# A change to a kernel

A Trainium2 kernel in raw Bass. Each change is traced through the code before it is run; then its result is given, and at the end why.

## The inputs

From the reference program:

~~~python
kernel_name = 'mk_macaron_d1_jaxref_r8_b66e17'
~~~

The reference program's inputs, by name, type and shape:

~~~text
L0_attn_x: float32 [4, 512, 128]
L0_attn_ln1_g: float32 [128]
L0_attn_ln1_b: float32 [128]
L0_attn_wq: float32 [128, 128]
L0_attn_wk: float32 [128, 128]
L0_attn_wv: float32 [128, 128]
L0_attn_wo: float32 [128, 128]
L0_attn_ln2_g: float32 [128]
L0_attn_ln2_b: float32 [128]
L0_attn_w1: float32 [128, 512]
L0_attn_w2: float32 [512, 128]
L0_ffn_router_W: float32 [128, 8]
L0_ffn_router_b: float32 [8]
L0_ffn_W1: float32 [8, 128, 512]
L0_ffn_b1: float32 [8, 512]
L0_ffn_W2: float32 [8, 512, 128]
L0_ffn_b2: float32 [8, 128]
~~~

## The kernel

This version passes the check below. Parts that the changes do not touch are left out, as marked.

~~~python
import numpy as np
import concourse.bass as bass
from concourse import mybir
from contextlib import ExitStack
P = 128
D = 128
B = 4
S = 512
TOK = B * S
T = TOK // P
GT = S // P
NG = T // GT
NE = 8
F = 512
FC = F // P
H = 16
DH = D // H
LEVELS = 256
HALF = LEVELS // 2
NT = (TOK + NE * (P - 1)) // P
NV = NG * NE
TPE = TOK // P
UPTO = [(S * (g + 1) + NE * (P - 1)) // P for g in range(NG)]
# ... lines 24 to 26 left out
SURE = (TOK - S - NE * (P - 1) + P - 1) // P
CODES = NE * TPE + 1
MEAN_AT, RSTD_AT, TOK_AT, LG_AT = D, D + 1, D + 2, D + 4
PW = LG_AT + NE
FILL = CODES * P * PW // P
UNROLL = 8
RING = 4
FIRST = 3
LEAD = 4
AHEAD = UNROLL + 2
BY_ACT = 2
# ... lines 38 to 44 stand in the diff
    return ap.broadcast_to(list(shape))
def macaron_kernel(nc, x_d, g1_d, b1_d, wq_d, wk_d, wv_d, wo_d, g2_d, b2_d, w1_d, w2_d,
                   rw_d, rb_d, ew1_d, eb1_d, ew2_d, eb2_d, out_d):
    f32, bf16, f16 = mybir.dt.float32, mybir.dt.bfloat16, mybir.dt.float16
    i16, i32, u32 = mybir.dt.int16, mybir.dt.int32, mybir.dt.uint32
# ... lines 50 to 60 left out
    with ctx:
        def sb(name, shape, dt=f32):
            return ctx.enter_context(nc.sbuf_tensor(name, shape, dt))
        def sem(name):
            return ctx.enter_context(nc.semaphore(name))
        x = sb("x", [P, T, D])
        xi = sb("xi", [P, T, D])
        xn = sb("xn", [P, T, D])
        stat = sb("stat", [P, GT, 6])
# ... lines 70 to 77 left out
        w1 = sb("w1", [D, F])
        w2 = sb("w2", [P, FC, D])
        rw = sb("rw", [D, NE])
        rwc = sb("rwc", [D, NE])
        avg = sb("avg", [P, P])
        rb = sb("rb", [P, NE])
        gb = sb("gb", [D, 4])
        eb1r = sb("eb1r", [NE * FC, P])
        ew = sb("ew", [P, NE, EW])
        ident = sb("ident", [P, P])
        ones_bf = sb("ones_bf", [P, P], bf16)
        before = sb("before", [P, P], bf16)
# ... lines 90 to 104 left out
        xnT = sb("xnT", [D, T, P])
# ... lines 106 to 132 left out
        ewc_own = sb("ewc_own", [P, UNROLL, CW])
        xT = sb("xT", [D, RING, P])
        hT = sb("hT", [P, RING, F])
        ysb = sb("ysb", [P, NT, D])
        Yg = xnT
        pay = sb("pay", [P, T, PW])
# ... lines 139 to 148 left out
        h1T = sb("h1T", [D, 2, S])
        eqrq = sb("eqrq", [D, 2, 2, S])
        eq, rq = eqrq[:, 0, :, :], eqrq[:, 1, :, :]
        Xp = eqrq[:, :, :, :].rearrange("p a b s -> p (a b s)")[:, 0:UNROLL * PW].rearrange("p (u w) -> p u w", w=PW)
        phiq = sb("phiq", [D, 2, S])
        ek = sb("ek", [P, 2, GT, D])
        rk = sb("rk", [P, 2, GT, D])
        phik = sb("phik", [P, 2, GT, D])
        vx = sb("vx", [P, 2, GT, D + 1])
        KVm = sb("KVm", [P, 2, D + H])
        den = sb("den", [P, 2, GT, H])
# ... lines 160 to 169 stand in the diff
        rw_in = sem("rw_in")
        eb_in = sem("eb_in")
        w_in = sem("w_in")
        ew_in = sem("ew_in")
        const_ready = sem("const_ready")
        pool_chain = sem("pool_chain")
        dve_chain = sem("dve_chain")
# ... lines 177 to 180 left out
        stats_ready = sem("stats_ready")
# ... lines 182 to 185 left out
        xnT_ps = sem("xnT_ps")
        xnT_ready = sem("xnT_ready")
        logits_ps = sem("logits_ps")
# ... lines 189 to 237 left out
        attT_ready = sem("attT_ready")
        wo_ps = sem("wo_ps")
        x2_ready = sem("x2_ready")
        h2_ready = sem("h2_ready")
# ... lines 242 to 249 stand in the diff
        res_ready = sem("res_ready")
        fill_ready = sem("fill_ready")
        fill_done = sem("fill_done")
        b2_halved = sem("b2_halved")
        pay_ready = sem("pay_ready")
        rank1_ps = sem("rank1_ps")
        pos_ready = sem("pos_ready")
# ... lines 257 to 267 left out
        LN = [(kind, b) for kind in ("m0", "a", "l", "m1") for b in range(B)]
        LN_AT = {k: i + 1 for i, k in enumerate(LN)}
# ... lines 270 to 284 left out
            return UPTO[g] - (UPTO[g - 1] if g else 0)
        def wait_xn(eng, g):
            if g < BY_ACT:
                eng.wait_ge(xn_by_act, g + 1)
# ... lines 289 to 295 stand in the diff
        @block.sync
        def _(sp):
            for g in range(NG):
                sp.dma_start(x[:, g * GT:(g + 1) * GT, :], x_v[:, g * GT:(g + 1) * GT, :]).then_inc(x_in[g], 16)
# ... lines 300 to 307 left out
            attention_weights = [(wq[:, :], wq_d), (wkv[:, 0:D], wk_d), (wkv[:, D:2 * D], wv_d), (wo[:, :], wo_d),
                             (w1[:, :], w1_d), (w2[:, :, :], w2_d.rearrange("(c p) d -> p c d", p=P))]
            for j, v in enumerate((g1_d, b1_d, g2_d, b2_d)):
                sp.dma_start(gb[:, j:j + 1], v.rearrange("(d a) -> d a", a=1)).then_inc(w_in, 16)
            def load_weights(t, e):
                sp.dma_start(ewc[t.ahead], ew[:, bass.ds(e, 1), 0:CW].squeeze(1)).then_inc(ewc_in[t.ahead], 16)
            def store_slots(k):
                sp.dma_start(slot_scr_v[:, k, :], ysb[:, k, :]).then_inc(y_stored[group_of(k)], 16)
# ... lines 316 to 319 left out
            for k in range(NT):
# ... lines 321 to 327 left out
                if 0 <= k - UNROLL < len(attention_weights):
                    sp.dma_start(*attention_weights[k - UNROLL]).then_inc(w_in, 16)
# ... lines 330 to 356 left out
        def _(pool):
# ... lines 358 to 363 left out
            g.memset(ident[:, :], 0.0).then_inc(pool_chain, 1)
# ... lines 365 to 373 left out
            g.memset(add_step[:, 1:2], float(TPE)).then_inc(pool_chain, 1)
# ... lines 375 to 377 left out
            g.memset(mhalf[:, :, :], -0.5).then_inc(const_ready, 1)
            pool.wait_ge(pool_chain, chain[0])
            g.affine_select(out=ident[:, :], in_=ident[:, :], compare_op=ALU.not_equal, fill=1.0, base=0,
                            pattern=[[-1, P]], channel_multiplier=1).then_inc(const_ready, 1)
            g.iota(prefer[:, :], [[-1, NE]], base=NE, channel_multiplier=0,
                   allow_small_or_imprecise_dtypes=True).then_inc(const_ready, 1)
            g.affine_select(out=before[:, :], in_=before[:, :], compare_op=ALU.is_gt, fill=0.0, base=0,
                            pattern=[[1, P]], channel_multiplier=-1).then_inc(const_ready, 1)
# ... lines 386 to 389 left out
            g.iota(ecap[:, :], [[TOK, NE]], base=0, channel_multiplier=0,
                   allow_small_or_imprecise_dtypes=True).then_inc(const_ready, 1)
# ... lines 392 to 395 left out
            g.tensor_tensor(out=sel_end[:, :, :], in0=sel_end[:, :, :], in1=sel_gap[:, :, :], op=ALU.subtract
                            ).then_inc(const_ready, 1)
            link(where(sel_step[:, :, :], ALU.not_equal, -NE * (NG - 1), [[NE, NG], [-1, NE]], 1, -1.0))
            link(where(sel_step[:, :, 0:NE - 1], ALU.not_equal, -NE * NG - 1, [[NE, NG], [-1, NE - 1]], 1, 1.0))
            where(sel_step[:, :, NE - 1:NE], ALU.not_equal, -NE * (NG - 1), [[NE, NG], [0, 1]], 1, 1.0
                  ).then_inc(const_ready, 1)
            def normaliser(at):
                kind, n = LN[at]
                pool.wait_ge(stats_ready, at + 1)
                a, ts = at % 2, slice(n * GT, (n + 1) * GT)
                v = pay[:, ts, RSTD_AT:RSTD_AT + 1] if kind == "m1" else mv[:, ts, 1:2]
                g.tensor_scalar(vin[:, a, :, 0:1], v, 1.0, EPS, ALU.mult, ALU.add).then_inc(pool_chain, 1)
                chain[0] += 1
                if kind == "m1":
# ... lines 410 to 412 left out
                if kind == "l" or kind == "m0" and n < BY_ACT:
                    g.tensor_scalar(nmean[:, a, :, :], mv[:, ts, 0:1], -1.0, None, ALU.mult).then_inc(pool_chain, 1)
# ... lines 415 to 417 left out
                    g.tensor_tensor(out=shift[:, ts, 0:1], in0=rstd[:, ts, 0:1], in1=nmean[:, a, :, :],
                                    op=ALU.mult).then_inc(rstd_ready, 1)
# ... lines 420 to 425 left out
                g.tensor_scalar(vin[:, a, :, 1:2], v, 1.0 + EPS, EPS * EPS, ALU.mult, ALU.add).then_inc(pool_chain, 1)
                g.tensor_scalar(nmean[:, a, :, :], mv[:, ts, 0:1], -1.0, None, ALU.mult).then_inc(pool_chain, 1)
# ... lines 428 to 430 left out
                g.tensor_tensor(out=shift[:, ts, :], in0=rstd[:, ts, :], in1=bc(nmean[:, a, :, :], [P, GT, 2]),
                                op=ALU.mult).then_inc(rstd_ready, 1)
            pool.wait_ge(const_ready, 2)
            for at in range(NG):
                normaliser(at)
            for i in range(NG):
                at = where(last_e, ALU.not_equal, -(NE * (i + 1) - 1), [[0, 1]], 1, -float(TPE * (NE - 1)))
                if i + 1 < NG:
                    link(at)
            at.then_inc(const_ready, 1)
            g.iota(rowid[:, :], [[1, P]], base=0, channel_multiplier=0,
                   allow_small_or_imprecise_dtypes=True).then_inc(const_ready, 1)
            g.iota(tileid[:, :], [[1, NT]], base=0, channel_multiplier=0,
                   allow_small_or_imprecise_dtypes=True).then_inc(const_ready, 1)
            g.iota(token1[:, :], [[P, T]], base=1, channel_multiplier=1,
                   allow_small_or_imprecise_dtypes=True).then_inc(const_ready, 1)
            for m_, pat in ((bmask[:, :, :], [[-DH, H], [0, DH]]), (hmask[:, :], [[-DH, H]])):
                link(g.affine_select(out=m_, in_=m_, compare_op=ALU.is_ge, fill=0.0, base=0,
# ... lines 449 to 455 stand in the diff
            g.memset(pay[:, :, TOK_AT + 1:LG_AT], 0.0).then_inc(pay_ready, 1)
            g.iota(pay[:, :, TOK_AT:TOK_AT + 1].bitcast(i32).squeeze(2), [[P, T]], base=0, channel_multiplier=1
                   ).then_inc(pay_ready, 1)
            g.memset(vx[:, :, :, D:D + 1], 1.0).then_inc(ones_ready, 1)
            def move_rows():
# ... lines 461 to 467 left out
                link(g.tensor_scalar(eidf[:, :], code[:, :], 1.0 / TPE, 0.5 / TPE - 0.5, ALU.mult, ALU.add))
                link(g.tensor_scalar(eidf[:, :], eidf[:, :], MAGIC, MAGIC, ALU.add, ALU.subtract))
# ... lines 470 to 484 left out
            def residuals(b):
                pool.wait_ge(h2_ready, b + 1)
                g.tensor_tensor(out=xi[:, b * GT:(b + 1) * GT, :], in0=xi[:, b * GT:(b + 1) * GT, :],
                                in1=x[:, b * GT:(b + 1) * GT, :], op=ALU.add).then_inc(res_ready, 1)
            def scatter_rows(b, part=range(GT)):
                pool.wait_ge(pos_ready, b + 1)
                for j in part:
                    t = b * GT + j
                    g.indirect_dma_start(out=row_scr, out_offset=bass.IndirectOffsetOnAxis(ap=posu1[:, t:t + 1], axis=0),
                                         in_=pay[:, t, :], in_offset=None).then_inc(scattered[b], 16)
            def store_rows():
                for k in range(NT):
                    t = Tile(k)
                    pool.wait_ge(o_ready, k + 1)
                    g.indirect_dma_start(
                        out=out_rows, in_=ysb[:, k, :], in_offset=None, bounds_check=TOK - 1, oob_is_err=False,
# ... lines 501 to 505 left out
            normaliser(LN_AT["a", 0] - 1)
            bring_back(2)
            normaliser(LN_AT["a", 1] - 1)
            bring_back(3, range(GT // 2))
# ... lines 510 to 515 stand in the diff
            for b in range(B - 1):
                residuals(b)
            normaliser(LN_AT["m1", 0] - 1)
            residuals(B - 1)
            pool.wait_ge(fill_done, 16 * len(range(0, FILL, T * D)))
            for b in range(1, B):
                scatter_rows(b - 1, range(GT // 2))
                normaliser(LN_AT["m1", b] - 1)
                scatter_rows(b - 1, range(GT // 2, GT))
            scatter_rows(B - 1)
            store_rows()
        @block.scalar
        def _(act):
            A = nc.scalar.activation
# ... lines 530 to 535 stand in the diff
            def chances(k):
                t = Tile(k)
                act.wait_ge(xp_in[t.ahead], 16 * (1 + t.round))
                A(ex1[:, t.ahead, :], Xp[:, t.ahead, LG_AT:PW], ACT.Exp).then_inc(ex1_ready, 1)
            def experts(m):
                for k in range(NT):
                    t = Tile(k)
                    act.wait_ge(h_ps, m * NT + 1 + t.k)
                    for c in range(FC):
                        last = A(hT[:, t.slot, c * P:(c + 1) * P], bank[2 + t.parity][:, c * P:(c + 1) * P],
                                 ACT.Relu, bias=ewc[t.ahead][:, B1_AT + c:B1_AT + c + 1])
# ... lines 547 to 549 left out
            def renormalise(g):
                act.wait_ge(rstd_ready, LN_AT["m0", g])
                for t in range(g * GT, (g + 1) * GT):
                    last = A(xn[:, t, :], x[:, t, :], ACT.Identity, scale=rstd[:, t, 0:1], bias=shift[:, t, 0:1])
# ... lines 554 to 557 left out
            take_xn(0, 0)
            take_xn(0, 1)
            renormalise(0)
            take_xn(0, 2)
            take_xn(0, 3)
# ... lines 563 to 569 left out
            act.wait_ge(w_in, 16 * 10)
            act.wait_ge(ones_ready, 1)
            def norm1(b):
                act.wait_ge(h1T_ps, b + 1)
                A(h1T[:, b % 2, :], bank[0][:, :], ACT.Identity, scale=gb[:, 0:1], bias=gb[:, 1:2]
                  ).then_inc(h1T_ready, 1)
            def normal1(b):
                act.wait_ge(rstd_ready, LN_AT["a", b])
                for t in range(b * GT, (b + 1) * GT if b else GT // 2):
                    last = A(h1[:, b % 2, t % GT, :], x[:, t, :], ACT.Identity, scale=rstd[:, t, 1:2], bias=shift[:, t, 1:2])
                last.then_inc(h1_ready, 1)
            def attention_input(b):
                act.wait_ge(rstd_ready, LN_AT["a", b])
                for t in range(b * GT, (b + 1) * GT):
                    last = A(xi[:, t, :], x[:, t, :], ACT.Identity, scale=rstd[:, t, 0:1], bias=shift[:, t, 0:1])
                last.then_inc(xi_ready, 1)
            def take_kv(b):
                s = b % 2
                act.wait_ge(k_ps, b + 1)
                A(ek[:, s, :, :], bank[3][:, :].rearrange("p (t d) -> p t d", d=D), ACT.Exp)
                A(rk[:, s, :, :], bank[3][:, :].rearrange("p (t d) -> p t d", d=D), ACT.Relu).then_inc(k_out, 1)
                act.wait_ge(v_ps, b + 1)
                A(vx[:, s, :, 0:D], bank[4][:, :].rearrange("p (t d) -> p t d", d=D), ACT.Copy).then_inc(v_out, 1)
            def take_q(b):
                s = b % 2
                act.wait_ge(q_ps, b + 1)
                A(eq[:, s, :], bank[2][:, :], ACT.Exp)
                A(rq[:, s, :], bank[2][:, :], ACT.Relu).then_inc(q_out, 1)
            def normal2(b):
                act.wait_ge(rstd_ready, LN_AT["l", b])
                for t in range(b * GT, (b + 1) * GT):
# ... lines 601 to 615 stand in the diff
            normal1(1)
            take_q(0)
            for b in range(B):
                if b + 1 < B:
                    norm1(b + 1)
                if b == 0:
                    attention_input(0)
                if b + 1 < B:
                    if b + 2 < B:
                        normal1(b + 2)
                    take_kv(b + 1)
# ... lines 627 to 632 stand in the diff
                    take_q(b + 1)
                    attention_input(b + 1)
                if b + 2 == B:
# ... lines 636 to 653 stand in the diff
                act.wait_ge(scattered[g], 16 * GT)
            for k in range(SURE):
                load_rows(act, Tile(k), codes[k])
            act.wait_ge(scattered[NG - 1], 16 * GT)
# ... lines 658 to 661 left out
        def _(pe):
            mm = nc.tensor.matmul
            def keep_warm(n):
                for _ in range(n):
                    mm(bank[2][:, :], ones_bf[:, :], bc(ones_bf[:, :].unsqueeze(1), [P, 4, P]), start=True, stop=True)
            pe.wait_ge(const_ready, 2)
            keep_warm(WARM_START // 2)
            def turn_xn(m, g):
                if m == 0:
# ... lines 671 to 676 stand in the diff
                    t = g * GT + j
# ... lines 678 to 683 stand in the diff
                if m == 1 and g >= 1:
                    pe.wait_ge(pos_ready, g)
                at = 0 if m else g % 2 * GT
                for j in range(GT):
                    last = mm(bank[logits_bank(m, g)][:, (at + j) * NE:(at + j + 1) * NE], xnT[:, g * GT + j, :], rwc[:, :], start=True, stop=True)
                last.then_inc(logits_ps, 1)
            def ranks():
                R = bank[3]
                pe.wait_ge(oh_ready, picks(0))
                pe.wait_ge(const_ready, 4)
                mm(bank[5][:, 4:5], oh[:, :, :].rearrange("p t e -> p (t e)"), ones_bf[:, 0:1], start=True, stop=True
# ... lines 695 to 697 left out
                mm(R[:, NE:T * NE], ones_bf[:, :], spread(0), start=True, stop=False, skip_group_check=True)
                mm(R[:, 0:NE], before[:, :], oh[:, 0, :], start=False, stop=False, skip_group_check=True)
                mm(R[:, NE:T * NE], before[:, :], oh[:, 1:T, :], start=False, stop=False, skip_group_check=True)
                pe.wait_ge(hits_ready, 1)
                pe.wait_ge(sums_ready, 1)
                mm(bank[5][0:NV, 0:1], sums[:, :, :].rearrange("p g e -> p (g e)"), hits[:, :], start=True, stop=True
                   ).then_inc(counts_ps, 1)
                for t in range(1, T - 1):
                    last = mm(R[:, (t + 1) * NE:T * NE], ones_bf[:, :], spread(t),
                              start=False, stop=t == T - 2, skip_group_check=True)
                last.then_inc(rank_ps, 1)
            def tile_list():
                pe.wait_ge(tcol_ready, 1)
                mm(bank[5][0:NV, 2:3], sel_end[:, :, :].rearrange("v g e -> v (g e)"), tcol[:, :], start=True, stop=True)
                mm(bank[5][0:NV, 3:4], sel_step[:, :, :].rearrange("v g e -> v (g e)"), tcol[:, :], start=True, stop=True).then_inc(steps_ps, 1)
                keep_warm(2)
                pe.wait_ge(inv_ready, 1)
                mm(bank[6][:, 0:NT], ones_v[0:NV - 1, :], inv[0:NV - 1, :], start=True, stop=True).then_inc(code_ps, 1)
            def ranks1(b):
# ... lines 717 to 721 left out
                mm(R, ones_bf[0:1, :], ecapb[0:1, :, :], start=True, stop=False, skip_group_check=True)
                mm(R, before[:, :], oh[:, ts, :], start=False, stop=False, skip_group_check=True)
                if b >= 1:
                    pe.wait_ge(ohsum_ready, b)
                    mm(R, ones_bf[:, :], bc(ohsum[:, :].unsqueeze(1), [P, GT, NE]), start=False, stop=False,
                       skip_group_check=True)
                for j in range(GT - 1):
                    last = mm(R[:, (j + 1) * NE:GT * NE], ones_bf[:, :],
# ... lines 730 to 732 left out
            def tile_list1():
                first = NG - PARTS
                mm(bank[4][:, 4:5], oh[:, :, :].rearrange("p t e -> p (t e)"), ones_bf[:, 0:1], start=True, stop=True
                   ).then_inc(hits_ps, 1)
                keep_warm(1)
                pe.wait_ge(hits_ready, 2)
                mm(bank[4][0:NV1, 0:1], sums[:, 0:PARTS, :].rearrange("p g e -> p (g e)"), hits[:, :], start=True, stop=True
                   ).then_inc(counts_ps, 1)
                keep_warm(2)
                pe.wait_ge(tcol_ready, 2)
                mm(bank[4][0:NV1, 2:3], sel_end[0:NV1, first:NG, :].rearrange("v g e -> v (g e)"), tcol1[:, :],
                   start=True, stop=True)
                mm(bank[4][0:NV1, 3:4], sel_step[0:NV1, first:NG, :].rearrange("v g e -> v (g e)"), tcol1[:, :],
                   start=True, stop=True).then_inc(steps_ps, 1)
                keep_warm(2)
                pe.wait_ge(inv_ready, 2)
                mm(bank[6][:, 0:NT], ones_v[0:NV1 - 1, :], inv1[0:NV1 - 1, :], start=True, stop=True).then_inc(code_ps, 1)
            def sources():
                pe.wait_ge(inq_ready, 1)
                for t in range(T):
                    pe.wait_ge(inr_ready, t + 1)
                    last = mm(bank[4][:, 0:NT], inr[:, t, :], inq[:, t, :], start=t == 0, stop=t == T - 1)
                last.then_inc(src_ps, 1)
            def experts(m, e):
                def turn(k):
# ... lines 758 to 762 left out
                    nc.tensor.transpose(bank[t.parity][:, 0:P], Xg[:, t.ahead, :], ident[:, :]).then_inc(xg_T, 1)
# ... lines 764 to 789 left out
            turn_xn(0, 0)
            turn_xn(0, 1)
            pe.wait_ge(rw_in, 32)
            mm(bank[4][:, 0:NE], avg[:, :], rw[:, :], start=True, stop=True).then_inc(rwmean_ps, 1)
            for g in range(NG):
                keep_warm(2)
                if g + 2 < NG:
                    turn_xn(0, g + 2)
                logits(0, g)
            pe.wait_ge(eb_in, 16)
            nc.tensor.transpose(bank[7][:, 0:NE * FC], eb1r[:, :], ident[0:NE * FC, 0:NE * FC]).then_inc(eb1_T, 1)
            keep_warm(8)
            ranks()
            keep_warm(2)
            tile_list()
            keep_warm(WARM_ROUTE // 2)
            sources()
            keep_warm(WARM_GATHER // 2)
            pe.wait_ge(eid_ready, 1)
            e = load_list(pe, eid[0:1, 0:NT], NE - 1)
            keep_warm(2)
            pe.wait_ge(w2_in, 16 * NE)
            experts(0, e)
            pe.wait_ge(w_in, 16 * 10)
            keep_warm(6)
            def turn1(b):
# ... lines 816 to 818 left out
                for j in range(GT):
                    last = nc.tensor.transpose(bank[0][:, j * P:(j + 1) * P], h1[:, b % 2, j, :], ident[:, :])
                last.then_inc(h1T_ps, 1)
            def keys_values(b):
# ... lines 823 to 825 left out
                for bk, at, done in ((3, 0, k_ps), (4, D, v_ps)):
                    for j in range(GT):
                        last = mm(bank[bk][:, j * D:(j + 1) * D], h1T[:, b % 2, j * P:(j + 1) * P],
                                  wkv[:, at:at + D], start=True, stop=True)
                    last.then_inc(done, 1)
            def queries(b):
                if b >= 1:
                    pe.wait_ge(q_out, b)
                mm(bank[2][:, :], wq[:, :], h1T[:, b % 2, :], start=True, stop=True).then_inc(q_ps, 1)
            def sum_kv(b):
# ... lines 836 to 838 left out
                for j in range(GT):
                    last = mm(bank[5][:, 0:D + 1], phik[:, s, j, :], vx[:, s, j, :], start=j == 0, stop=j == GT - 1)
                last.then_inc(kvsum_ps, 1)
            def numerators(b):
# ... lines 843 to 847 left out
                for j in range(GT):
                    last = mm(bank[6 + j // 2][:, (j % 2) * (D + H):(j % 2 + 1) * (D + H)],
                              phiq[:, s, j * P:(j + 1) * P], KVm[:, s, :], start=True, stop=True)
                last.then_inc(num_ps, 1)
            def turn_att(b):
                pe.wait_ge(att_ready, b + 1)
                for j in range(GT):
                    last = nc.tensor.transpose(bank[1][:, j * P:(j + 1) * P], att[:, b % 2, j, :], ident[:, :])
                last.then_inc(attT_ps, 1)
            def project(b):
                pe.wait_ge(attT_ready, b + 1)
                for j in range(GT):
                    last = mm(bank[6][:, j * P:(j + 1) * P], attT[:, b % 2, j * P:(j + 1) * P], wo[:, :],
                              start=True, stop=True)
                last.then_inc(wo_ps, 1)
            def turn2(b):
                pe.wait_ge(h2_ready, b + 1)
                if b >= 1:
                    pe.wait_ge(h2T_ready, b)
                for j in range(GT):
                    last = nc.tensor.transpose(bank[0][:, j * P:(j + 1) * P], h1[:, b % 2, j, :], ident[:, :])
                last.then_inc(h2T_ps, 1)
            def up2(b, chunks=range(FC)):
# ... lines 871 to 893 stand in the diff
            for b in range(B):
                more = b + 1 < B
                sum_kv(b)
                if more:
# ... lines 898 to 901 left out
                else:
                    turn2(0)
                    up2(0, range(3))
                turn_att(b)
                if more:
                    queries(b + 1)
                else:
# ... lines 909 to 927 stand in the diff
            pe.wait_ge(list_ready, 1)
            e = load_list(pe, lists[0:1, 0, :], NE - 1)
            keep_warm(8)
            experts(1, e)
        @block.vector
        def _(dve):
            chain = [0]
            v = nc.vector
            def link(ins):
                chain[0] += 1
                ins.then_inc(dve_chain, 1)
                dve.wait_ge(dve_chain, chain[0])
            def later(ins):
                chain[0] += 1
                ins.then_inc(dve_chain, 1)
                return chain[0]
            def statistics(kind, n, src, at=mv):
                for j in range(GT):
                    last = v.bn_stats(stat[:, j, :], src[:, n * GT + j, :])
                link(last)
                for j in range(GT):
                    last = v.bn_aggr(at[:, n * GT + j, :], stat[:, j, :])
                last.then_inc(stats_ready, 1)
                dve.wait_ge(stats_ready, LN_AT[kind, n])
            def normalise(dst, src, n):
                for j in range(GT):
                    t = n * GT + j
                    last = v.tensor_scalar(dst(j), src[:, t, :], mv[:, t, 0:1], rstd[:, t, 0:1],
                                           ALU.subtract, ALU.mult)
                return last
            def pick(m, g, n=1):
                ts, nt = slice(g * GT, (g + n) * GT), n * GT
                lg_at = pay[:, ts, LG_AT:PW] if m else lg[:, ts, :]
                scale = pay[:, ts, RSTD_AT:RSTD_AT + 1] if m else rstd[:, ts, 0:1]
                dve.wait_ge(logits_ps, m * NG + g + n)
                dve.wait_ge(rstd_ready, LN_AT[f"m{m}", g + n - 1])
                link(v.tensor_tensor(out=lg_at,
                                     in0=bank[logits_bank(m, g)][:, 0:nt * NE].rearrange("p (t e) -> p t e", e=NE),
                                     in1=bc(scale, [P, nt, NE]), op=ALU.mult))
                link(v.tensor_tensor(out=lg_at, in0=lg_at,
                                     in1=bc(rb[:, :].unsqueeze(1), [P, nt, NE]), op=ALU.add))
                link(v.tensor_reduce(lmax[:, ts], lg_at, AX, ALU.max))
                v.tensor_tensor(out=lg_at, in0=lg_at, in1=bc(lmax[:, ts].unsqueeze(2), [P, nt, NE]),
                                op=ALU.subtract).then_inc(lg_ready, 1)
                dve.wait_ge(lg_ready, picks(m, g))
                if m == 0 and g == 0:
                    dve.wait_ge(const_ready, 3)
                link(v.scalar_tensor_tensor(out=key[:, ts, :], in0=lg_at, scalar=0.0,
                                            in1=bc(prefer[:, :].unsqueeze(1), [P, nt, NE]),
                                            op0=ALU.is_ge, op1=ALU.mult))
                link(v.tensor_reduce(kmax[:, ts], key[:, ts, :], AX, ALU.max))
                v.tensor_tensor(out=oh[:, ts, :], in0=key[:, ts, :], in1=bc(kmax[:, ts].unsqueeze(2), [P, nt, NE]),
                                op=ALU.is_equal).then_inc(oh_ready, 1)
            def gates():
                dve.wait_ge(ex_ready, 1)
                link(v.tensor_reduce(psum_e[:, :], ex[:, :, :], AX, ALU.add))
                link(v.reciprocal(gate[:, :], psum_e[:, :]))
                link(v.tensor_scalar(gate[:, :], gate[:, :], 0.5, None, ALU.mult))
            def row_hits(tiles):
                for t in tiles:
                    v.tensor_scalar(inr[:, t, :], rowid[:, :], rf[:, t:t + 1], token1[:, t:t + 1],
                                    ALU.is_equal, ALU.mult).then_inc(inr_ready, 1)
# ... lines 990 to 992 left out
            def route():
                dve.wait_ge(oh_ready, picks(0))
                dve.wait_ge(const_ready, 11)
# ... lines 996 to 998 left out
                link(v.tensor_scalar(tcol[:, :], bank[5][0:NV, 0:1], 1.0 / P, (P - 1.0) / P - 0.498046875,
                                     ALU.mult, ALU.add))
                v.tensor_scalar(tcol[:, :], tcol[:, :], MAGIC, MAGIC, ALU.add, ALU.subtract).then_inc(tcol_ready, 1)
                dve.wait_ge(rank_ps, 1)
                R = bank[3]
                link(v.tensor_tensor(out=v3[:, :, :], in0=R[:, 0:T * NE].rearrange("p (t e) -> p t e", e=NE),
                                     in1=bc(ecap[:, :].unsqueeze(1), [P, T, NE]), op=ALU.add))
                v3_done = later(v.tensor_tensor(out=v3[:, :, :], in0=v3[:, :, :], in1=oh[:, :, :], op=ALU.mult))
                dve.wait_ge(dve_chain, v3_done)
                link(v.tensor_reduce(pos[:, :], v3[:, :, :], AX, ALU.add))
                link(v.tensor_scalar(qf[:, :], pos[:, :], 1.0 / P, -0.498046875, ALU.mult, ALU.add))
# ... lines 1010 to 1012 left out
                dve.wait_ge(dve_chain, steps_done)
                v.tensor_scalar(inv[:, :], tileid[0:NV, :], steps[:, 0:1], steps[:, 1:2], ALU.is_ge, ALU.mult
                                ).then_inc(inv_ready, 1)
                dve.wait_ge(dve_chain, qf_done)
# ... lines 1017 to 1030 left out
                v.scalar_tensor_tensor(out=posu[:, :], in0=ktok[:, :], scalar=float(P), in1=rf[:, :],
                                       op0=ALU.mult, op1=ALU.add).then_inc(posu_ready, 1)
                gates()
            def place(b):
                ts = slice(b * GT, (b + 1) * GT)
                R = bank[5][:, GT * NE:2 * GT * NE].rearrange("p (t e) -> p t e", e=NE)
                dve.wait_ge(rank1_ps, b + 1)
                link(v.tensor_tensor(out=v3[:, ts, :], in0=R, in1=oh[:, ts, :], op=ALU.mult))
                with nc.allow_low_precision(reason="a sum of one whole number below 2 to the 14 and zeros"):
                    v.tensor_reduce(posu1[:, ts], v3[:, ts, :], AX, ALU.add).then_inc(pos_ready, 1)
                if b + 1 < NG:
                    with nc.allow_low_precision(reason="sums of up to 16 ones"):
                        v.tensor_reduce(ohsum[:, :], oh[:, 0:(b + 1) * GT, :].rearrange("p t e -> p e t"), AX, ALU.add
                                        ).then_inc(ohsum_ready, 1)
            def list_tiles():
# ... lines 1046 to 1050 left out
                v.tensor_scalar(tcol1[:, :], tcol1[:, :], MAGIC, MAGIC, ALU.add, ALU.subtract).then_inc(tcol_ready, 1)
# ... lines 1052 to 1061 left out
            def experts(m):
# ... lines 1063 to 1066 left out
                def take_y(k):
                    t = Tile(k)
                    dve.wait_ge(y_ps, m * NT + 1 + t.k)
                    if m == 0:
                        v.tensor_tensor(out=ysb[:, t.k, :], in0=bank[4 + t.parity][:, 0:D],
                                        in1=ewc[t.ahead][:, B2_AT:W2_AT], op=ALU.add).then_inc(y_ready, 1)
# ... lines 1073 to 1076 left out
                def normal(k):
# ... lines 1078 to 1081 left out
                    v.tensor_scalar(Xg[:, t.ahead, :], Xp[:, t.ahead, 0:D], Xp[:, t.ahead, MEAN_AT:MEAN_AT + 1],
                                    Xp[:, t.ahead, RSTD_AT:RSTD_AT + 1], ALU.subtract, ALU.mult).then_inc(xg_ready, 1)
                def combine_rows(k):
# ... lines 1085 to 1089 left out
                    v.scalar_tensor_tensor(out=ysb[:, k, :], in0=ysb[:, k, :], scalar=gate1[:, k:k + 1],
                                           in1=Xp[:, t.ahead, 0:D], op0=ALU.mult, op1=ALU.add).then_inc(o_ready, 1)
# ... lines 1092 to 1106 left out
            def take_back(tiles):
# ... lines 1108 to 1110 left out
                for t in tiles:
                    x_done = v.scalar_tensor_tensor(out=x[:, t, :], in0=Yg[:, t, :], scalar=gate[:, t:t + 1],
                                                    in1=x[:, t, :], op0=ALU.mult, op1=ALU.add)
                link(x_done)
                for t in tiles:
                    stat_done = v.bn_stats(stat[:, t % GT, :], x[:, t, :])
                if (tiles[-1] + 1) % GT == 0:
                    link(stat_done)
                    for t in range(g * GT, (g + 1) * GT):
                        mv_done = v.bn_aggr(mv[:, t, :], stat[:, t % GT, :])
                    mv_done.then_inc(stats_ready, 1)
            def combine(g):
                dve.wait_ge(yb_in[g], 16 * GT)
                for t in range(g * GT, (g + 1) * GT):
                    last = v.scalar_tensor_tensor(out=x[:, t, :], in0=Yg[:, t, :], scalar=gate[:, t:t + 1],
                                                  in1=x[:, t, :], op0=ALU.mult, op1=ALU.add)
# ... lines 1127 to 1130 left out
            def renormalise(g):
                dve.wait_ge(rstd_ready, LN_AT["m0", g])
                normalise(lambda j: xn[:, g * GT + j, :], x, g).then_inc(xn_ready, 1)
            dve.wait_ge(const_ready, 2)
            for i in range(NG):
                last = v.tensor_reduce(sums[:, i, :], ident[:, 0:(NG - i) * GT * NE].rearrange("p (t e) -> p e t", e=NE),
                                       AX, ALU.add)
# ... lines 1138 to 1141 left out
            v.tensor_tensor(out=rwc[:, :], in0=rw[:, :], in1=bank[4][:, 0:NE], op=ALU.subtract).then_inc(rwc_ready, 1)
            begin0(2)
            begin0(3)
            pick(0, 0, 2)
            renormalise(2)
            pick(0, 2, 2)
            renormalise(3)
            dve.wait_ge(eb1_T, 1)
            v.tensor_copy(ew[:, :, B1_AT:B2_AT], bank[7][:, 0:NE * FC].rearrange("p (e c) -> p e c", c=FC)
# ... lines 1151 to 1153 left out
            def begin(b):
                if b < 2:
                    dve.wait_ge(stats_ready, LN_AT["a", b])
# ... lines 1157 to 1159 left out
            def phi(dst, e, r, done):
                v.scalar_tensor_tensor(out=dst, in0=e, scalar=1.0, in1=r, op0=ALU.min, op1=ALU.add).then_inc(done, 1)
# ... lines 1162 to 1165 left out
            def phi_q(b):
                s = b % 2
                dve.wait_ge(q_out, b + 1)
                phi(phiq[:, s, :], eq[:, s, :], rq[:, s, :], phiq_ready)
# ... lines 1170 to 1176 stand in the diff
                v.tensor_scalar(KVm[:, s, D:D + H], hmask[:, :], bank[5][:, D:D + 1], None, ALU.mult
                                ).then_inc(KVm_ready, 1)
            def divide(b):
                s = b % 2
                dve.wait_ge(num_ps, b + 1)
                nd = [bank[6 + j][:, 0:2 * (D + H)].rearrange("p (t n) -> p t n", t=2) for j in range(2)]
                for j in range(2):
                    last = v.tensor_scalar(den[:, s, 2 * j:2 * j + 2, :], nd[j][:, :, D:D + H], 1e-6, None, ALU.add)
                link(last)
                link(v.reciprocal(rden[:, s, :, :], den[:, s, :, :]))
                for j in range(2):
                    ts = slice(2 * j, 2 * j + 2)
                    last = v.tensor_tensor(
                        out=att[:, s, ts, :].rearrange("p t (h e) -> p t h e", e=DH),
                        in0=nd[j][:, :, 0:D].rearrange("p t (h e) -> p t h e", e=DH),
                        in1=bc(rden[:, s, ts, :].unsqueeze(3), [P, 2, H, DH]), op=ALU.mult)
                last.then_inc(att_ready, 1)
            def residual(b):
                dve.wait_ge(wo_ps, b + 1)
                dve.wait_ge(xi_ready, b + 1)
                xb = xi[:, b * GT:(b + 1) * GT, :]
                v.tensor_tensor(out=xb, in0=bank[6][:, :].rearrange("p (t d) -> p t d", d=D), in1=xb, op=ALU.add
                                ).then_inc(x2_ready, 1)
            def begin2(b):
                dve.wait_ge(x2_ready, b + 1)
                statistics("l", b, xi)
            def quantise(b, chunks=range(FC)):
# ... lines 1204 to 1216 stand in the diff
                last = v.tensor_scalar(h1[:, 0, t, :], x[:, t, :], mv[:, t, 0:1], rstd[:, t, 1:2], ALU.subtract, ALU.mult)
            last.then_inc(h1_half_ready, 1)
            begin(1)
            phi_k(0)
            begin(2)
            phi_q(0)
            for b in range(B):
# ... lines 1224 to 1227 left out
                if b + 1 < B:
# ... lines 1229 to 1231 left out
                if b + 1 == B:
                    quantise(0, range(3))
                residual(b)
                if b + 1 < B:
# ... lines 1236 to 1244 stand in the diff
                dve.wait_ge(w2_ps, b + 1)
                dve.wait_ge(res_ready, b + 1)
                v.tensor_tensor(out=pay[:, b * GT:(b + 1) * GT, 0:D],
                                in0=bank[6 + b % 2][:, :].rearrange("p (t d) -> p t d", d=D),
# ... lines 1249 to 1254 stand in the diff
            experts(1)
_INS = ['L0_attn_x', 'L0_attn_ln1_g', 'L0_attn_ln1_b', 'L0_attn_wq', 'L0_attn_wk', 'L0_attn_wv', 'L0_attn_wo',
        'L0_attn_ln2_g', 'L0_attn_ln2_b', 'L0_attn_w1', 'L0_attn_w2', 'L0_ffn_router_W', 'L0_ffn_router_b',
        'L0_ffn_W1', 'L0_ffn_b1', 'L0_ffn_W2', 'L0_ffn_b2']
_OUTS = [((B, S, D), 'float32')]
def kernel(**inputs):
# ... lines 1261 to 1270 left out
    for i, (shape, dtype) in enumerate(_OUTS):
# ... lines 1272 to 1277 left out
~~~

## The check

Each version is built for the chip and then run in the instruction-level simulator with its race detector on. The run must end, and the outputs must be finite and agree with the reference within bounds. A version can fail by a data race, a semaphore race, a deadlock, NaN or inf, wrong values, a read of memory that it has not written, or a refusal by the build. The simulator fills memory that was never written with NaN and refuses most reads of bytes that still belong to an earlier tile.

## Change 1, to the kernel above

~~~diff
--- before.py
+++ after.py
@@ -38,7 +38,6 @@
 WARM_START, WARM_FRONT, WARM_ROUTE, WARM_GATHER, WARM_STEP, WARM_TAIL = 14, 6, 16, 14, 6, 10
 EPS = 1e-5
 MAGIC = 1.5 * 2.0 ** 23
-QBASE = 2.0 ** 23
 W1_AT, B1_AT, B2_AT, W2_AT, EW = 0, F, F + FC, F + FC + D, F + FC + D + FC * D
 CW = W2_AT
 def bc(ap, shape):
@@ -160,10 +159,8 @@
         rden = sb("rden", [P, 2, GT, H])
         att = sb("att", [P, 2, GT, D])
         attT = sb("attT", [D, 2, S])
-        qa = ysb[:, 0:FC * S // D, :].rearrange("p (c a) d -> p c (a d)", c=FC)
-        qb = ewc_own[:, 0:FC, 0:S]
+        level = ewc_own[:, 0:FC, 0:S // 2].bitcast(i16)
         actT = sb("actT", [P, 2, FC, S])
-        gelu_bias = sb("gelu_bias", [P, 1])
         ewc = [ewc_own[:, u, :] for u in range(UNROLL)]
         bank = [ctx.enter_context(nc.psum_tensor(f"bank{i}", [P, 512], f32)) for i in range(8)]
         x_in = [sem(f"x_in{g}") for g in range(NG)]
@@ -242,8 +239,8 @@
         h2T_ps = sem("h2T_ps")
         h2T_ready = sem("h2T_ready")
         u_ps = sem("u_ps")
-        qa_ready = sem("qa_ready")
-        qb_ready = sem("qb_ready")
+        gb_ready = sem("gb_ready")
+        level_ready = sem("level_ready")
         act_ready = sem("act_ready")
         w2_ps = sem("w2_ps")
         x3_ready = sem("x3_ready")
@@ -289,7 +286,11 @@
             else:
                 eng.wait_ge(xn_ready, g + 1 - BY_ACT)
         def xn_bank(m, g):
-            return 1 if m else g % 2
+            return 0 if m else g % 2
+        def hidden_bank(c):
+            return bank[(2, 3, 4, 1)[c]]
+        def row_bank(b, j):
+            return bank[(7, 6, 1, 3)[j]] if b + 1 == B else bank[6 + b % 2]
         def logits_bank(m, g):
             return 5 if m or g < 2 else 6
         block = ctx.enter_context(nc.Block())
@@ -449,7 +450,6 @@
                                      pattern=pat, channel_multiplier=1))
                 g.affine_select(out=m_, in_=m_, compare_op=ALU.is_ge, fill=0.0, base=DH - 1,
                                 pattern=[[-s_, n_] for s_, n_ in pat], channel_multiplier=-1).then_inc(const_ready, 1)
-            g.memset(gelu_bias[:, :], -0.1 * HALF).then_inc(const_ready, 1)
             where(whole[:, :], ALU.is_ge, NE - 1, [[0, 1]], -1, -0.498046875).then_inc(pay_ready, 1)
             g.iota(ecapb[:, :, :], [[0, GT], [TOK, NE]], base=0, channel_multiplier=0,
                    allow_small_or_imprecise_dtypes=True).then_inc(pay_ready, 1)
@@ -510,6 +510,8 @@
             normaliser(LN_AT["a", 2] - 1)
             bring_back(3, range(GT // 2, GT))
             normaliser(LN_AT["a", 3] - 1)
+            pool.wait_ge(w_in, 16 * 10)
+            g.tensor_scalar(gb[:, 2:4], gb[:, 2:4], 10.0, None, ALU.mult).then_inc(gb_ready, 1)
             g.tensor_scalar(ew[:, :, B2_AT:W2_AT], ew[:, :, B2_AT:W2_AT], 0.5, None, ALU.mult).then_inc(b2_halved, 1)
             for b in range(B):
                 normaliser(LN_AT["l", b] - 1)
@@ -530,6 +532,11 @@
             def take_xn(m, g):
                 act.wait_ge(xnT_ps, m * NG + g + 1)
                 A(xnT[:, g * GT:(g + 1) * GT, :], bank[xn_bank(m, g)][:, :], ACT.Copy).then_inc(xnT_ready, 1)
+            def take_last_xn():
+                for n, bk in enumerate((0, 4)):
+                    act.wait_ge(xnT_ps, 2 * NG + n)
+                    A(xnT[:, T - GT + 2 * n:T - GT + 2 * n + 2, :], bank[bk][:, 2 * n * P:(2 * n + 2) * P], ACT.Copy
+                      ).then_inc(xnT_ready, 1)
             def exponentials():
                 act.wait_ge(lg_ready, picks(0))
                 A(ex[:, :, :], lg[:, :, :], ACT.Exp).then_inc(ex_ready, 1)
@@ -601,15 +608,15 @@
                     last = A(h1[:, b % 2, t % GT, :], xi[:, t, :], ACT.Identity, scale=rstd[:, t, 0:1], bias=shift[:, t, 0:1])
                 last.then_inc(h2_ready, 1)
             def norm2(b):
+                if b == 0:
+                    act.wait_ge(gb_ready, 1)
                 act.wait_ge(h2T_ps, b + 1)
                 A(h1T[:, b % 2, :], bank[0][:, :], ACT.Identity, scale=gb[:, 2:3], bias=gb[:, 3:4]
                   ).then_inc(h2T_ready, 1)
             def lookup(b, chunks=range(FC)):
                 for c in chunks:
-                    act.wait_ge(qb_ready, b * FC + c + 1)
-                    level = qb[:, c, :].bitcast(i16).rearrange("p (n two) -> p n two", two=2)[:, :, 0]
-                    A(actT[:, b % 2, c, :], level, ACT.Gelu_apprx_tanh, scale=0.1,
-                      bias=gelu_bias[:, 0:1]).then_inc(act_ready, 1)
+                    act.wait_ge(level_ready, b * FC + c + 1)
+                    A(actT[:, b % 2, c, :], level[:, c, :], ACT.Gelu_apprx_tanh, scale=0.1).then_inc(act_ready, 1)
             normal1(0)
             norm1(0)
             take_kv(0)
@@ -627,6 +634,7 @@
                 else:
                     norm2(0)
                     normal2(1)
+                    normal2(2)
                 act.wait_ge(attT_ps, b + 1)
                 A(attT[:, b % 2, :], bank[1][:, :], ACT.Copy).then_inc(attT_ready, 1)
                 if b + 1 < B:
@@ -636,18 +644,19 @@
                     normal2(0)
             norm2(1)
             lookup(0)
-            for b in range(B):
-                if b + 2 < B:
-                    normal2(b + 2)
-                if b + 1 < B:
-                    lookup(b + 1, range(2))
-                if b + 2 < B:
-                    norm2(b + 2)
-                if b >= 1:
-                    take_xn(1, b - 1)
-                if b + 1 < B:
-                    lookup(b + 1, range(2, FC))
-            take_xn(1, NG - 1)
+            normal2(3)
+            lookup(1, range(2))
+            norm2(2)
+            lookup(1, range(2, FC))
+            norm2(3)
+            lookup(2, range(2))
+            take_xn(1, 0)
+            lookup(2, range(2, FC))
+            lookup(3, range(2))
+            take_xn(1, 1)
+            lookup(3, range(2, FC))
+            take_xn(1, 2)
+            take_last_xn()
             act.wait_ge(list_ready, 1)
             codes = load_list(act, lists[0:1, 1, 0:UNROLL], CODES - 1)
             for g in range(NG - 1):
@@ -671,6 +680,7 @@
                     pe.wait_ge(x_in[g], 16)
                 else:
                     pe.wait_ge(x3_ready, g + 1)
+                    pe.wait_ge(h2T_ready, B)
                 if g >= 2 - m:
                     pe.wait_ge(xnT_ready, m * NG + g - 1 + m)
                 for j in range(GT):
@@ -678,6 +688,22 @@
                     last = nc.tensor.transpose(bank[xn_bank(m, g)][:, j * P:(j + 1) * P],
                                                pay[:, t, 0:D] if m else x[:, t, :], ident[:, :])
                 last.then_inc(xnT_ps, 1)
+            def turn_last(j):
+                pe.wait_ge(x3_ready, NG + j)
+                if j == 0:
+                    pe.wait_ge(xnT_ready, 2 * NG - 1)
+                turned = nc.tensor.transpose(bank[0 if j < 2 else 4][:, j * P:(j + 1) * P],
+                                             pay[:, T - GT + j, 0:D], ident[:, :])
+                if j % 2 == 1:
+                    turned.then_inc(xnT_ps, 1)
+            def logits_last(n):
+                pe.wait_ge(xnT_ready, 2 * NG + n)
+                if n == 0:
+                    pe.wait_ge(pos_ready, NG - 1)
+                for j in range(2 * n, 2 * n + 2):
+                    last = mm(bank[5][:, j * NE:(j + 1) * NE], xnT[:, T - GT + j, :], rwc[:, :], start=True, stop=True)
+                if n == 1:
+                    last.then_inc(logits_ps, 1)
             def logits(m, g):
                 pe.wait_ge(xnT_ready, m * NG + g + 1)
                 pe.wait_ge(rwc_ready, 1)
@@ -871,23 +897,27 @@
                 pe.wait_ge(h2T_ready, b + 1)
                 for c in chunks:
                     n = b * FC + c
-                    if n >= 3:
-                        pe.wait_ge(qa_ready, n - 2)
-                    mm(bank[2 + n % 3][:, :], w1[:, c * P:(c + 1) * P], h1T[:, b % 2, :], start=True, stop=True
+                    if b >= 1:
+                        pe.wait_ge(level_ready, n - FC + 1)
+                    mm(hidden_bank(c)[:, :], w1[:, c * P:(c + 1) * P], h1T[:, b % 2, :], start=True, stop=True
                        ).then_inc(u_ps, 1)
             def down2(b):
                 if b >= 2:
-                    pe.wait_ge(x3_ready, b - 1)
+                    pe.wait_ge(x3_ready, 3 if b + 1 == B else b - 1)
                 pe.wait_ge(act_ready, (b + 1) * FC)
                 for j in range(GT):
                     if j == 1 and b >= 1:
                         logits(1, b - 1)
                     if j == GT - 1 and b >= 1:
                         ranks1(b - 1)
+                        if b + 1 == B:
+                            turn_last(0)
+                            turn_last(1)
                     for c in range(FC):
-                        last = mm(bank[6 + b % 2][:, j * P:(j + 1) * P], actT[:, b % 2, c, j * P:(j + 1) * P],
+                        last = mm(row_bank(b, j)[:, j * P:(j + 1) * P], actT[:, b % 2, c, j * P:(j + 1) * P],
                                   w2[:, c, :], start=c == 0, stop=c == FC - 1)
-                last.then_inc(w2_ps, 1)
+                    if j + 1 == GT or b + 1 == B:
+                        last.then_inc(w2_ps, 1)
             turn1(0)
             keys_values(0)
             queries(0)
@@ -909,19 +939,22 @@
                     turn2(1)
                 project(b)
             up2(0, range(3, FC))
-            for b in range(B):
+            up2(1)
+            turn2(2)
+            down2(0)
+            turn2(3)
+            for b in range(1, B):
                 if b + 1 < B:
                     up2(b + 1)
-                if b + 2 < B:
-                    turn2(b + 2)
-                if b >= 1:
-                    turn_xn(1, b - 1)
+                turn_xn(1, b - 1)
                 down2(b)
+            turn_last(2)
+            logits_last(0)
+            keep_warm(1)
+            turn_last(3)
             keep_warm(4)
-            turn_xn(1, NG - 1)
-            keep_warm(3)
-            logits(1, NG - 1)
-            keep_warm(6)
+            logits_last(1)
+            keep_warm(5)
             ranks1(NG - 1)
             tile_list1()
             keep_warm(WARM_ROUTE // 2)
@@ -1170,7 +1203,7 @@
             def mask_kv(b):
                 s = b % 2
                 if b == 0:
-                    dve.wait_ge(const_ready, 14)
+                    dve.wait_ge(const_ready, 13)
                 dve.wait_ge(kvsum_ps, b + 1)
                 v.tensor_tensor(out=KVm[:, s, 0:D], in0=bank[5][:, 0:D], in1=bmask[:, :, :].rearrange("p h e -> p (h e)"),
                                 op=ALU.mult)
@@ -1204,13 +1237,10 @@
                 for c in chunks:
                     n = b * FC + c
                     dve.wait_ge(u_ps, n + 1)
-                    v.tensor_scalar(qa[:, c, :], bank[2 + n % 3][:, :], 10.0, QBASE + HALF, ALU.mult, ALU.add
-                                    ).then_inc(qa_ready, 1)
-                    dve.wait_ge(qa_ready, n + 1)
                     if b >= 1:
                         dve.wait_ge(act_ready, n - FC + 1)
-                    v.tensor_scalar(qb[:, c, :], qa[:, c, :], QBASE, QBASE + LEVELS - 1, ALU.max, ALU.min
-                                    ).then_inc(qb_ready, 1)
+                    v.tensor_scalar(level[:, c, :], hidden_bank(c)[:, :], -float(HALF), HALF - 1.0, ALU.max, ALU.min
+                                    ).then_inc(level_ready, 1)
             begin(0)
             dve.wait_ge(rstd_ready, LN_AT["a", 0])
             for t in range(GT // 2, GT):
@@ -1236,9 +1266,8 @@
                     phi_q(b + 1)
             begin2(B - 1)
             quantise(0, range(3, FC))
-            for b in range(B):
-                if b + 1 < B:
-                    quantise(b + 1)
+            for b in range(B - 1):
+                quantise(b + 1)
                 if b >= 1:
                     pick(1, b - 1)
                     place(b - 1)
@@ -1249,6 +1278,24 @@
                                 in1=xi[:, b * GT:(b + 1) * GT, :], op=ALU.add).then_inc(x3_ready, 1)
                 dve.wait_ge(x3_ready, b + 1)
                 statistics("m1", b, pay[:, :, 0:D], pay[:, :, MEAN_AT:RSTD_AT + 1])
+            def last_rows(j):
+                t = T - GT + j
+                dve.wait_ge(w2_ps, B + j)
+                v.tensor_tensor(out=pay[:, t, 0:D], in0=row_bank(B - 1, j)[:, j * P:(j + 1) * P], in1=xi[:, t, :], op=ALU.add
+                                ).then_inc(x3_ready, 1)
+                dve.wait_ge(x3_ready, B + j)
+                return later(v.bn_stats(stat[:, j, :], pay[:, t, 0:D]))
+            dve.wait_ge(res_ready, B)
+            last_rows(0)
+            pick(1, NG - 2)
+            last_rows(1)
+            place(NG - 2)
+            last_rows(2)
+            dve.wait_ge(dve_chain, last_rows(3))
+            for j in range(GT):
+                last = v.bn_aggr(pay[:, T - GT + j, MEAN_AT:RSTD_AT + 1], stat[:, j, :])
+            last.then_inc(stats_ready, 1)
+            dve.wait_ge(stats_ready, LN_AT["m1", B - 1])
             pick(1, NG - 1)
             place(NG - 1)
             list_tiles()
~~~

### Trace

1. Hunks in order.
- `QBASE`, `qa`, `qb`, `gelu_bias` go. `level` is an i16 view of `ewc_own[:, 0:4, 0:256]`, shape [128,4,512].
- `qa_ready`/`qb_ready` become `gb_ready`/`level_ready`.
- `xn_bank(1,·)` is bank 0. `hidden_bank` is 2,3,4,1. `row_bank` for the last block is 7,6,1,3.
- Pool: one memset leaves `const_ready`; `gb[:, 2:4]` is multiplied by 10.
- Act: `take_last_xn`; `norm2(0)` waits `gb_ready`; `lookup` reads `level`; `normal2(2)` and the tail are reordered.
- PE: `turn_last`, `logits_last`, new waits in `up2`/`down2`, and a new schedule.
- DVE: `const_ready` 13, one-instruction `quantise`, `last_rows`.

2. Arithmetic. Formerly 10u+128 was rounded at 2^23 and clamped to 0..255, and its low half gave 0.1·q−12.8. Now `gb[:, 2:4]*10` makes u ten times larger, the clamp is −128..127, and `scale=0.1` undoes it. The value is the same if the write to i16 rounds to nearest. The Trainium skill does not say how that conversion rounds, so a small doubt remains. Rounding differences from scaling earlier move only values near a half step.

3. Is `gb` written before its reads and after its loads? Four gb loads and six attention weights make ten increments of 16; Pool waits 160. `norm2(0)` waits `gb_ready` 1. `norm1` reads only columns 0:2, disjoint from 2:4. Closed.

4. `const_ready`: printed increments are mhalf, ident, prefer, before, ecap, sel_end, sel_step, last_e, rowid, tileid, token1 = 11, matching `wait_ge(const_ready, 11)`; the two masks make 13. The removed memset was 14, and 13 covers both masks.

5. `level` storage. 256 fp32 are 512 i16, matching a bank's 512 columns. The SBUF output is 2-byte, so the narrow PSUM-write rule does not apply. Each write of b≥1 waits `act_ready, n - FC + 1`: n=4 waits 1, n=15 waits 12, the lookup of the same chunk one block earlier. For b=0, `u_ps` follows PE's `experts(0)` and Act's `norm2(0)`, so those readers of `ewc` are past. Later expert loads lie in lines left out; `list_ready` comes after every lookup.

6. Hidden banks. `up2(0, range(3))` uses 2,3,4 as before. Chunk 3 uses bank 1, after `project(3)`, which waits `attT_ready` 4, so Act's copy out of bank 1 is done. `up2(1)` waits `level_ready` 1..4; `up2(3)` waits 9..12. Each is the read of the same bank in the block before.

7. Moved `normal2(2)`: it writes h1 slot 0, read by `turn2(0)`; `norm2(0)` just before waits `h2T_ps` 1. Could its wait on `rstd_ready` for ("l",2) block attT(3)? It needs `begin2(2)`, which is not printed, but only `begin2(B - 1)` stands after the loop; at b=3 the remaining unseen place precedes `residual(3)`, and `residual(2)` has run. No printed line forms a cycle. `normal2(3)` writes slot 1 after `norm2(1)` waited `h2T_ps` 2.

8. h1T: `norm2(2)` overwrites slot 0 after `h2T_ps` 3, and `turn2(2)` follows all of `up2(0)` and `up2(1)` on PE, whose matmuls complete in program order. `norm2(3)` overwrites slot 1 after `turn2(3)`, later than `up2(1)`. Both are ordered.

9. Progress of the loop.
- PE: up2(1), turn2(2) (h2T_ready 2), down2(0) (act_ready 4), turn2(3) (h2T_ready 3).
- Act: lookup(0), normal2(3), two chunks of lookup(1), norm2(2), two more, norm2(3).
- DVE: quantise(1), then w2_ps 1. Quantise(1) needs only up2(1) and lookup(0).
- b=1: up2(2) needs level_ready 5..8; turn_xn(1,0) needs x3_ready 1 and h2T_ready 4; Act reaches norm2(3) without it. down2(1) reaches logits(1,0), needing xnT_ready 5 from take_xn(1,0), after two chunks of lookup(2). DVE's quantise(2) runs before pick(1,0), with u_ps 9..12 already sent.
- b=2: the same with up2(3), take_xn(1,1) and xnT_ready 6. b=3: act_ready 16 precedes take_xn(1,2), which supplies xnT_ready 7. No cycle.

10. Bank 0 shared between h2 turns and payload turns: `pe.wait_ge(h2T_ready, B)` puts turn_xn(1,0) after norm2(3)'s read. For g=1,2 `xnT_ready` 5 and 6 cover the previous copy; `turn_last(0)` waits 7.

11. actT: lookup(2) reuses slot 0, read by down2(0). Its `level_ready` 9 comes from quantise(2), which DVE runs after `w2_ps` 1. lookup(3) follows `w2_ps` 2 likewise.

12. Output banks. down2(0) in bank 6 waits lookup(0), whose chunk 3 is quantised after `begin2(B - 1)` waited `x2_ready` 4, so residual(3) has read bank 6. down2(2) waits x3_ready 1 before reusing 6. down2(3) waits x3_ready 3, freeing 7 and 6; act_ready 16 implies level_ready 16, freeing 1 and 3. DVE reading bank 7 while PE writes 6 is then no bank collision.

13. Tail counts. w2_ps is 1,2,3, then 4,5,6,7; `last_rows(j)` waits 4+j. x3_ready is 3 after the loop, then 4..7; `turn_last(j)` waits 4+j. xnT_ps is 7, then 8 and 9; take_last waits 8 and 9; `logits_last` waits xnT_ready 8 and 9. logits_ps reaches 8, as `pick(1, 3)` asks.

14. Tail interlock: PE at j=3 runs ranks1(2), needing pick(1,2). DVE has last_rows(0) on w2_ps 4, then pick(1,2) on logits_ps 7, both sent earlier. `turn_last(1)` needs x3_ready 5; last_rows(1) needs w2_ps 5 only. place(2) needs rank1_ps 3, already issued. last_rows(2) and (3) follow w2_ps 6 and 7. Pool's normaliser for m1,3 comes after a scatter on pos_ready 3, which place(2) gives before the last statistics. It drains.

15. Bank 5: `logits_last(0)` waits pos_ready 3, so DVE finished reading the rank columns, and pick(1,2) read its logits earlier. ranks1(2)'s accumulation is closed, so start=True there loses nothing. Bank 4: quantise(3) has read it; tile_list1 comes after xnT_ready 9. keep_warm's bank 2 was read by quantise(3) chunk 0, before level_ready 16.

16. Statistics: each bn_stats waits its x3_ready; the final dve_chain wait is cumulative and covers all four before bn_aggr. `stats_ready` rises once to 16. `res_ready` B precedes every xi read.

17. Operands: Pool's tensor_scalar is in SBUF; i16 activation input was used before; the omitted bias matches the existing Exp calls. Nothing found breaks a rule. The riskiest new access is bank 0's reuse by turn_xn, closed by `pe.wait_ge(h2T_ready, B)`; the remaining doubt is the i16 rounding. The forecast is a pass.

Verdict before the run: it passes the check (chance of passing: 85 in 100).

### Result

The version passed the check. It also gave the right result on a Trainium2 chip.

## Why change 1 passed

A near version failed with a data race:

~~~text
PsumBankConflict: PSUM bank conflict (core 0): PE WRITE(bank0) and the earlier Activation READ(bank0) both use PSUM bank 0, partitions 0-31, and nothing orders them: the earlier instruction is Activation instruction #195 and engine PE is only synchronized with Activation instructions through #192.
Prior Instruction I-1517 : ACT Activation wait:S[h2T_ps]>=4 out=[dt.float32@h1T_set+512:[[1024, 128], [1, 512]]] in=[dt.float32@bank0_set:[[512, 128], [1, 512]], dt.float32@gb_set+3:[[4, 128], [1, 1]], dt.float32@gb_set+2:[[4, 128], [1, 1]], 0] func=ActivationFunctionType.Identity  update:S[h2T_ready]++1
[cut]
~~~

From that version to this one:

~~~diff
--- before.py
+++ after.py
@@ -681,5 +681,5 @@
                 else:
                     pe.wait_ge(x3_ready, g + 1)
-                    pe.wait_ge(h2T_ready, min(B, g + 3))
+                    pe.wait_ge(h2T_ready, B)
                 if g >= 2 - m:
                     pe.wait_ge(xnT_ready, m * NG + g - 1 + m)
~~~

The easiest place to break was the reuse of PSUM bank 0. `xn_bank(1, g)` is now 0, the bank into which `turn2` puts the second-norm transposes that `norm2` reads. On PE, `turn2(3)` is issued before `turn_xn(1, 0)`, so `norm2(3)` on Act still has to read bank 0 when the payload transposes are due. `pe.wait_ge(h2T_ready, B)` holds PE until `norm2(3)` has made the fourth increment.

The near version had `min(B, g + 3)`, which is 3 at g = 0 and is met by `norm2(2)`. The message fits: the prior Activation waits `S[h2T_ps]>=4` and writes h1T at offset 512, so it is `norm2(3)`, #195. PE was synchronized only through #192, likely `norm2(2)`, since two `lookup(1, range(2, FC))` instructions lie between. The PE writer, which the message does not name, is likely the first transpose of `turn_xn(1, 0)`.

The other PE waits there do not help. `x3_ready` 1 rests on `down2(0)`, and `up2(2)` waits `h2T_ready` 3. Later reuse is covered by `xnT_ready` 5 and 6, and by 7 in `turn_last`.

The rule comes from the message and the PSUM page: two engines on one bank and quadrant must be ordered by a semaphore. The page says that hardware raises `PSUM_COLLISION` instead of stalling. The near version on a chip: not run.

The trace in hindsight. Step 10 decided it, naming the wait and the read by norm2(3); step 17 chose it as the riskiest access.

Step 16 is false in "`res_ready` B precedes every xi read": that wait precedes only the reads in `last_rows`; the loop's adds follow `dve.wait_ge(res_ready, b + 1)`, and `begin2` reads xi earlier still.

Step 7 rested on left-out lines for the place of `begin2(2)`. Step 5 rested on them for the later expert loads, and step 4 for any increments not printed. The passes settle step 2's doubt as far as the check's bounds reach, on the simulator and, by its own run, on the chip. The simulator pass also settles step 7's deadlock question.

To carry over. When a change moves a PE write onto a PSUM bank that another engine still reads, find the last reader of the preceding contents in issue order and check that the semaphore count waited for includes that reader at the first trip.
